# A change to a kernel

A Trainium2 kernel in raw Bass. Each change is traced through the code before it is run; then its result is given, and at the end why.

## The inputs

The reference program's inputs, by name, type and shape:

~~~text
x: float32 [16, 256, 256]
ctx_1024: float32 [16, 120, 256]
L0_attn_norm1_w: float32 [256]
L0_attn_norm2_w: float32 [256]
L0_attn_conv_w: float32 [256, 4]
L0_attn_conv_b: float32 [256]
L0_attn_wq: float32 [256, 256]
L0_attn_wk: float32 [256, 256]
L0_attn_wv: float32 [256, 256]
L0_attn_wb: float32 [256, 16]
L0_attn_wa: float32 [256, 16]
L0_attn_wo: float32 [256, 256]
L0_attn_wg: float32 [256, 691]
L0_attn_wu: float32 [256, 691]
L0_attn_wd: float32 [691, 256]
L0_xattn_Wq: float32 [256, 256]
L0_xattn_bq: float32 [256]
L0_xattn_Wk: float32 [256, 256]
L0_xattn_bk: float32 [256]
L0_xattn_Wv: float32 [256, 256]
L0_xattn_bv: float32 [256]
L0_xattn_Wo: float32 [256, 256]
L0_xattn_bo: float32 [256]
L0_ffn_Wr: float32 [256, 8]
L0_ffn_br: float32 [8]
L0_ffn_W1: float32 [8, 256, 1024]
L0_ffn_b1: float32 [8, 1024]
L0_ffn_W2: float32 [8, 1024, 512]
L0_ffn_b2: float32 [8, 512]
L0_ffn_W3: float32 [8, 512, 256]
L0_ffn_b3: float32 [8, 256]
~~~

## The kernel

This version passes the check below. Parts that the changes do not touch are left out, as marked.

~~~python
import math
from contextlib import ExitStack
from functools import partial
import concourse.bass as bass
from concourse import mybir
F32 = mybir.dt.float32
I32 = mybir.dt.int32
U32 = mybir.dt.uint32
ALU = mybir.AluOpType
ACT = mybir.ActivationFunctionType
AX = mybir.AxisListType.X
P = 128
NB, T, D = 16, 256, 256
G = D // P
J = T // P
JB, TB = J, P
R, Q, V = 8, 4, 4
CHUNKS = TB // R
H, HD = 16, 16
KC = 4
INNER = int(D * 2.7)
IC = -(-INNER // P)
# ... lines 23 to 28 left out
REGION = NTOK + P
# ... lines 30 to 36 left out
def pipeline(eng, count, depth, body, base=0, after=0, between={}):
    first = depth - 1 + (0 if base >= 2 else 2)
    def at(step):
        items = [base + step - d if 0 <= step - d < count else None for d in range(depth)]
        body(*(None if n is None else (n, n % 2, n // 2) for n in items))
    def looped(i, c):
        c += base
        return i * 2 + c, c % 2, i + c // 2
    loops = (count - first - after) // 2
    for step in range(first):
        at(step)
    with eng.Fori(0, loops) as i:
        for u in range(2):
            body(*(looped(i, first + u - d) for d in range(depth)))
    for step in range(first + 2 * loops, count + depth - 1):
        at(step)
        between.get(step, lambda: None)()
# ... lines 54 to 62 left out
def scan_state(arena, sem):
    s = {n: shaped(arena(math.prod(dims)), dims) for n, dims in (
        ("q", (2, TB, HD)), ("k", (2, TB, HD)),
        ("vo", (2, HD, TB)),
        ("gate", (JB, 2, 2, TB)),
        ("nab", (JB, 2, TB)),
        ("S", (2, R, HD, HD)),
        ("kn", (2, R, HD)),
        ("sk", (2, V, HD, HD + 1)),
        ("w", (2, HD)), ("outer", (2, HD, HD)), ("so", (2, Q, HD, HD)))}
# ... lines 73 to 77 left out
def next_keys(nc, s, jb, t, u, n):
    nc.vector.tensor_tensor(s["kn"][:, :, u:u + n], s["k"][:, :, bass.ds(t, n)],
                            s["nab"][:, jb, :, bass.ds(t, n)].rearrange("p h (t o) -> p h t o", o=1).to_broadcast([P, 2, n, HD]),
                            ALU.mult).then_inc(s["kn_done"], 1)
def next_values(nc, s, jb, vo, t, u, n):
    nc.vector.tensor_tensor(s["sk"][:, :, u:u + n, :, HD], vo[:, :, :, bass.ds(t, n)].rearrange("p h d t -> p h t d"),
                            s["gate"][:, jb, :, 0, bass.ds(t, n)].rearrange("p h (t o) -> p h t o", o=1).to_broadcast([P, 2, n, HD]),
# ... lines 85 to 88 left out
def scan_step(nc, dve, s, jb, vo, c, u, last=False):
# ... lines 90 to 93 left out
    keys = jb * (2 * CHUNKS - 1) + c * 2
    values = jb * (4 * CHUNKS - 1) + c * 4
    before, now = s["S"][:, :, (u - 1) % R], s["S"][:, :, u]
    for h in range(2):
        dve.wait_ge(s["S_done"], n(h))
        if h == 0 and u % 4 == 0:
            dve.wait_ge(s["kn_done"], keys + (1 if u or first else 0))
        nc.vector.tensor_tensor(s["sk"][:, h, u % V, :, 0:HD], before[:, h], s["kn"][:, h, u:u + 1].to_broadcast([P, HD, HD]),
                                ALU.mult).then_inc(s["sk_done"], 1)
    for h in range(2):
        dve.wait_ge(s["sk_done"], n(h))
        if h == 0 and u % 2 == 0:
            dve.wait_ge(s["v_done"], values + (max(u // 2, 1) if first else u // 2))
        nc.vector.tensor_reduce(s["w"][:, h], s["sk"][:, h, u % V], AX, ALU.add).then_inc(s["w_done"], 1)
    for h in range(2):
        dve.wait_ge(s["w_done"], n(h))
        nc.vector.tensor_tensor(s["outer"][:, h], s["w"][:, h].rearrange("p (v o) -> p v o", o=1).to_broadcast([P, HD, HD]),
                                s["k"][:, h, bass.ds(t, 1)].to_broadcast([P, HD, HD]), ALU.mult).then_inc(s["outer_done"], 1)
# ... lines 112 to 115 left out
    for h in range(2):
# ... lines 117 to 119 left out
        nc.vector.scalar_tensor_tensor(now[:, h], before[:, h], s["gate"][:, jb, h, 1, bass.ds(t, 1)], s["outer"][:, h],
                                       ALU.mult, ALU.add).then_inc(s["S_done"], 1)
def scan_chunk(nc, dve, s, jb, vo, c, last=False):
    for u in range(R):
        scan_step(nc, dve, s, jb, vo, c, u, last)
def read_out(nc, pool, s, jb, vo, c, z, h):
# ... lines 126 to 131 left out
    nc.gpsimd.tensor_tensor(x, s["S"][:, h, z * Q:(z + 1) * Q],
                            s["q"][:, h, now].rearrange("p t (o d) -> p t o d", o=1).to_broadcast([P, Q, HD, HD]),
                            ALU.mult).then_inc(s["S_read"][h], 1)
    pool.wait_ge(s["S_read"][h], done + 3)
    for f, half in enumerate((8, 4, 2)):
        nc.gpsimd.tensor_tensor(x[:, :, :, 0:half], x[:, :, :, 0:half], x[:, :, :, half:2 * half], ALU.add).then_inc(s["o_fold"][h], 1)
# ... lines 138 to 140 left out
def store_o(sp, s, k, jb, vo):
    for h in range(2):
        sp.wait_ge(s["o_done"][h], 1 + (jb + 1) * (TB // Q))
        sp.dma_start(k["o"][jb, h * (NB // 4):(h + 1) * (NB // 4)].rearrange("m g q (h d) t -> (m g q h) d t", d=HD), vo[:, h]).then_inc(s["o_out"], 16)
def front_and_scan(nc, sem, w, k, s, arena):
    ident = k["ident"]
    with ExitStack() as ctx:
# ... lines 148 to 160 left out
        taps = wkv[:].rearrange("p (c g f) -> p c g f", c=KC, g=G)
        xc = sb("xc", [P, 2, G, 2, TB])
        st = sb("st", [P, 3, G, 2 * TB])
        bst = sb("bst", [48, 2, TB])
        raw_q, raw_k, vo = (sb(n, [P, 2, HD, TB]) for n in ("raw_q", "raw_k", "vo"))
        values = [vo, s["vo"]]
        squares = shaped(arena(HD * TB), (HD, TB))
        lens, roots, rn = shaped(arena(4 * TB), (2, 2, TB)), sb("roots", [P, 2, 2, TB]), sb("rn", [P, 2, 2, TB])
        alpha_bias, len_eps = sb("alpha_bias", [P, 1]), sb("len_eps", [P, 1])
        wk, wv = (wkv[:, i * G * D:(i + 1) * G * D].rearrange("p (g n) -> p g n", g=G) for i in range(2))
        bk, bkp = sb("bk", [P, G]), sb("bkp", [P, G, 2])
        bv, ones = sb("bv", [1, D]), sb("ones", [1, CTX])
        number, bit, parity = sb("number", [P, 1], I32), sb("bit", [P, 1], I32), sb("parity", [P, 2])
        ct, cT = sb("ct", [CTX, 2, D]), sb("cT", [P, 2, G, CTX])
        kE = shaped(arena(2 * G * 2 * CTX), (2, G, 2, CTX))
        vP = sb("vP", [CTX, 2, H // 2, 2, 2 * HD])
        pT = ps("pT", [P, G, 2, TB])
        pp = ps("pp", [P, 4, G, 2 * TB])
        pa = ps("pa", [P, G, 2 * TB])
        pc = ps("pc", [P, G, CTX])
        pk = pa[:, :, 0:CTX]
        pv = ps("pv", [P, D])
        small_in, w_in, zeroed, set_up, n1_scaled, kv_in, taps_done, parity_done, bkp_done, halo_done = (
            sem("f_" + n) for n in ("small_in", "w_in", "zeroed", "set_up", "n1_scaled", "kv_in", "taps_done", "parity_done", "bkp_done", "halo_done"))
        x_in, ct_in, kv_out = ([sem(f"f_{n}{i}") for i in range(2)] for n in ("x_in", "ct_in", "kv_out"))
        out = [sem(f"f_out_{n}") for n in "qkvg"]
        (ss_done, ms_done, rstd_done, xn_done, T_done, tail_done, xT_done, conv_done, xc_done, proj_done, evac_done) = (
            sem("f_" + n) for n in ("ss_done", "ms_done", "rstd_done", "xn_done", "T_done", "tail_done", "xT_done", "conv_done",
                                    "xc_done", "proj_done", "evac_done"))
        raw_in = {n: [sem(f"f_raw_in_{n}{h}") for h in range(2)] for n in "kqv"}
        gate_in = [sem(f"f_gate_in{h}") for h in range(2)]
        gate_done, nab_done, sq_done, fold_done, root_done, rn_done, norm_done = (
            sem("f_" + n) for n in ("gate_done", "nab_done", "sq_done", "fold_done", "root_done", "rn_done",
                                    "norm_done"))
        cT_done, cT_out, k_done, v_done, kE_done, vP_done = (
            sem("f_" + n) for n in ("cT_done", "cT_out", "k_done", "v_done", "kE_done", "vP_done"))
        M = NB // 2
        NSMALL, NW = 4, 5
        SETUPS = 12
        TAPS = KC * G
        block = ctx.enter_context(nc.Block())
        @block.sync
        def _(sp):
            def load_rows(jb):
                def load(a):
                    n, s, m = a
                    if since(n, 2):
                        sp.wait_ge(xn_done, (n - 1) * 2)
                    sp.dma_start(xt[:, s], w["x"].rearrange("(m q) (j p) f -> j m p q f", q=2, p=P)[jb, bass.ds(n - jb * M, 1)]
                                 .rearrange("m p q f -> p (m q) f")).then_inc(x_in[s], 16)
                pipeline(sp, M, 1, load, base=jb * M)
# ... lines 212 to 225 stand in the diff
            load_rows(1)
            sp.wait_ge(conv_done, 2 * M * TAPS)
            for t, name in ((wk, "Wk"), (wv, "Wv")):
                sp.dma_start(t, w["L0_xattn_" + name].rearrange("(g p) n -> p g n", p=P)).then_inc(kv_in, 16)
            def contexts(a, b, c):
                if a:
                    n, slot, m = a
                    if since(n, 2):
                        sp.wait_ge(cT_done, n - 1)
                    sp.dma_start(ct[:, slot], w["ctx_1024"][bass.ds(n, 1)].rearrange("o c f -> c (o f)")).then_inc(ct_in[slot], 16)
                if c:
                    n, slot, m = c
                    sp.wait_ge(kE_done, (n + 1) * 2 * G)
                    sp.dma_start(k["kE"][bass.ds(n, 1)].rearrange("o p x -> p (o x)"), kE[:, slot].rearrange("p g a c -> p (g a c)")).then_inc(kv_out[slot], 16)
                    sp.wait_ge(vP_done, (n + 1) * 2)
                    sp.dma_start(k["vP"][bass.ds(n, 1)].rearrange("o p x -> p (o x)"), vP[:, slot].rearrange("c h a d -> c (h a d)")).then_inc(kv_out[slot], 16)
            pipeline(sp, NB, 3, contexts)
            for h in range(2):
                load_raw(1, h)
            for i in range(2):
                sp.wait_ge(kv_out[i], 32 * (NB // 2))
            store_o(sp, s, k, 0, values[0])
            sp.wait_ge(s["o_out"], 32)
        @block.gpsimd
        def _(pool):
            nc.gpsimd.memset(wba[:], 0.0).then_inc(set_up, 1)
            nc.gpsimd.memset(ident[:], 0.0).then_inc(zeroed, 1)
            nc.gpsimd.memset(k["exponent"][:], -0.5).then_inc(set_up, 1)
            nc.gpsimd.memset(k["eps"][:, 0], D * RMS_EPS).then_inc(set_up, 1)
            nc.gpsimd.memset(k["eps"][:, 1], LN_EPS).then_inc(set_up, 1)
            nc.gpsimd.memset(xT[:], 0.0).then_inc(set_up, 1)
            nc.gpsimd.memset(alpha_bias[:], GATE_BIAS).then_inc(set_up, 1)
            nc.gpsimd.memset(len_eps[:], RMS_EPS).then_inc(set_up, 1)
            nc.gpsimd.memset(ones[:], 1.0).then_inc(set_up, 1)
            nc.gpsimd.memset(vP[:], 0.0).then_inc(set_up, 1)
            nc.gpsimd.iota(number[:], [[0, 1]], base=0, channel_multiplier=1).then_inc(set_up, 1)
            nc.gpsimd.memset(s["S"][:, :, R - 1], 0.0).then_inc(set_up, 1)
            pool.wait_ge(zeroed, 1)
            nc.gpsimd.affine_select(out=ident[:], in_=ident[:], compare_op=ALU.not_equal, fill=1.0, base=0,
                                    pattern=[[-1, P]], channel_multiplier=1).then_inc(set_up, 1)
            pool.wait_ge(set_up, SETUPS)
            def inverse_rms(a):
                if a:
                    n, slot, m = a
                    pool.wait_ge(ss_done, (n + 1) * 2)
                    nc.gpsimd.tensor_tensor(ms[:, slot], ss[:, slot], k["eps"][:, 0], ALU.add).then_inc(ms_done, 1)
                    pool.wait_ge(ms_done, n + 1)
                    nc.gpsimd.tensor_tensor(rstd[:, slot], ms[:, slot], k["exponent"][:], ALU.pow).then_inc(rstd_done, 1)
            pipeline(pool, M, 1, inverse_rms)
            for h in range(2):
                pool.sem_inc(s["S_read"][h], 2)
                pool.sem_inc(s["o_done"][h], 1)
            pool.wait_ge(norm_done, 4)
            def outputs(c):
                for z in range(R // Q):
                    for h in range(2):
                        read_out(nc, pool, s, 0, values[0], c, z, h)
            for a in range(2):
                inverse_rms((M + a, a, M // 2))
                outputs(a)
            with pool.Fori(0, M // 2 - 1) as i:
                for u in range(2):
                    inverse_rms((i * 2 + (M + 2 + u), u, i + (M // 2 + 1)))
                    outputs(i * 2 + (2 + u))
            with pool.Fori(M, CHUNKS) as c:
                outputs(c)
        @block.vector
        def _(dve):
            dve.wait_ge(set_up, SETUPS)
            nc.vector.tensor_scalar(bit[:], number[:], HD.bit_length() - 1, 1, ALU.logical_shift_right, ALU.bitwise_and).then_inc(parity_done, 1)
            dve.wait_ge(parity_done, 1)
            nc.vector.tensor_copy(parity[:, 1:2], bit[:]).then_inc(parity_done, 1)
            dve.wait_ge(parity_done, 2)
            nc.vector.tensor_scalar(parity[:, 0:1], parity[:, 1:2], -1.0, 1.0, ALU.mult, ALU.add).then_inc(parity_done, 1)
            dve.wait_ge(small_in, 16 * NSMALL)
            nc.vector.tensor_scalar(n1[:], n1[:], float(D) ** 0.5, None, ALU.mult).then_inc(n1_scaled, 1)
            def step(a, b):
                if a:
                    n, slot, m = a
                    dve.wait_ge(rstd_done, n + 1)
                    if since(n, 2):
                        dve.wait_ge(T_done, n - 1)
                    for q in range(2):
                        nc.vector.tensor_scalar(xn[:, slot, q], xt[:, slot, q], rstd[:, slot, q:q + 1], None, ALU.mult).then_inc(xn_done, 1)
                if b:
                    n, slot, m = b
                    dve.wait_ge(xT_done, (n + 1) * G)
                    if since(n, 1):
                        dve.wait_ge(xc_done, n)
                    for c in range(KC):
                        for g in range(G):
                            src = xT[:, slot, g, :, c:c + TB]
                            if c == 0:
                                ins = nc.vector.tensor_scalar(acc[:, g], src, cw[:, g, 0:1], cb[:, g:g + 1], ALU.mult, ALU.add)
                            else:
                                dve.wait_ge(conv_done, n * TAPS + ((c - 1) * G + g + 1))
                                ins = nc.vector.scalar_tensor_tensor(acc[:, g], src, cw[:, g, c:c + 1], acc[:, g], ALU.mult, ALU.add)
                            ins.then_inc(conv_done, 1)
            def lengths(jb, h):
                p = jb * 2 + h
                def gates():
# ... lines 327 to 334 stand in the diff
                    for half in (8, 4, 2, 1):
                        if half < 8:
                            dve.wait_ge(fold_done, folds)
                        dst = squares[:, 0:half] if half > 1 else lens[:, h, i:i + 1]
                        nc.vector.tensor_tensor(dst, squares[:, 0:half], squares[:, half:2 * half], ALU.add).then_inc(fold_done, 1)
# ... lines 340 to 358 stand in the diff
                nc.vector.tensor_scalar(bkp[:, g], parity[:], bk[:, g:g + 1], None, ALU.mult).then_inc(bkp_done, 1)
# ... lines 360 to 369 stand in the diff
            dve.wait_ge(nab_done, 2)
            dve.wait_ge(norm_done, 4)
            scan_start(nc, s, 0, values[0])
            scan_chunk(nc, dve, s, 0, values[0], 0)
            with dve.Fori(1, CHUNKS - 2) as c:
                scan_chunk(nc, dve, s, 0, values[0], c)
            for h in range(2):
                parts = list(lengths(1, h))
                for u in range(R):
                    scan_step(nc, dve, s, 0, values[0], CHUNKS - 2 + h, u, last=h == 1)
                    if u % 2:
                        parts.pop(0)()
            dve.wait_ge(s["S_done"], 2 + 2 * TB)
            for h in range(2):
                normalise(1, h, 0)
            for h in range(2):
                dve.wait_ge(s["S_read"][h], 2 + TB // Q)
                normalise(1, h, 1)
            for h in range(2):
                dve.wait_ge(raw_in["v"][h], 32)
            dve.wait_ge(nab_done, 4)
            dve.wait_ge(norm_done, 8)
            scan_start(nc, s, 1, values[1])
        @block.scalar
        def _(act):
            with nc.allow_non_contiguous_dma(reason="small vectors"):
                act.dma_start(n1[:], column(w["L0_attn_norm1_w"])).then_inc(small_in, 16)
                act.dma_start(cb[:], column(w["L0_attn_conv_b"])).then_inc(small_in, 16)
                for g in range(G):
                    act.dma_start(cw[:, g], w["L0_attn_conv_w"][g * P:(g + 1) * P, :]).then_inc(small_in, 16)
                act.wait_ge(small_in, 16 * NSMALL)
                for i, name in enumerate(("L0_attn_wq", "L0_attn_wk", "L0_attn_wv")):
                    act.dma_start(wqkv[:, i], w[name].rearrange("(g p) n -> p g n", p=P)).then_inc(w_in, 16)
                act.wait_ge(set_up, 1)
                act.dma_start(wba[:, :, 0:H], w["L0_attn_wb"].rearrange("(g p) n -> p g n", p=P)).then_inc(w_in, 16)
                act.dma_start(wba[:, :, 32:32 + H], w["L0_attn_wa"].rearrange("(g p) n -> p g n", p=P)).then_inc(w_in, 16)
                act.dma_start(bk[:], column(w["L0_xattn_bk"])).then_inc(small_in, 16)
                act.dma_start(bv[:], row(w["L0_xattn_bv"], 1)).then_inc(small_in, 16)
            act.wait_ge(n1_scaled, 1)
            act.wait_ge(set_up, SETUPS)
            for c in range(KC):
                for g in range(G):
                    nc.scalar.activation(taps[:, c, g], ident[:], ACT.Copy, scale=cw[:, g, c:c + 1]).then_inc(taps_done, 1)
            def step(jb, a, b, c):
                if a:
                    n, slot, m = a
                    act.wait_ge(x_in[slot], m * 16 + 16)
                    if since(n, 2):
                        act.wait_ge(T_done, n - 1)
                    for q in range(2):
                        nc.scalar.activation(xn[:, slot, q], xt[:, slot, q], ACT.Square, accum_out=ss[:, slot, q:q + 1]).then_inc(ss_done, 1)
                if c:
# ... lines 422 to 437 left out
                if c:
                    projected(jb, c, 1)
                if a:
                    n, slot, m = a
                    act.wait_ge(T_done, n + 1)
                    if since(n, 2):
                        act.wait_ge(conv_done, (n - 1) * TAPS)
                    pair = bass.ds(n - jb * M, 1)
                    if jb:
                        nc.scalar.activation(xT[:, slot, :, :, 0:KC - 1], tail[:, pair].rearrange("p m g q t -> p (m g) q t"), ACT.Copy).then_inc(halo_done, 1)
                    for g in range(G):
                        nc.scalar.activation(xT[:, slot, g, :, KC - 1:], pT[:, g], ACT.Copy, scale=n1[:, g:g + 1]).then_inc(xT_done, 1)
                        if not jb:
                            nc.scalar.activation(tail[:, pair, g].rearrange("p m q t -> p (m q) t"), pT[:, g, :, TB - KC + 1:], ACT.Copy,
                                                 scale=n1[:, g:g + 1]).then_inc(tail_done, 1)
                if c:
                    projected(jb, c, 2)
                    gates(jb, c)
            def projected(jb, c, i):
                n, slot, m = c
                act.wait_ge(proj_done, n * 4 + (i + 1))
                if since(n, 1):
                    act.wait_ge(out[i], n * 16)
                nc.scalar.activation(st[:, i], pp[:, i], ACT.Copy).then_inc(evac_done, 1)
                act.wait_ge(evac_done, n * 4 + (i + 1))
                act.dma_start(k["qkv"][jb, i, bass.ds(n - jb * M, 1)].rearrange("m g q p t -> p (m g q) t"),
                              st[:, i].rearrange("p g (q t) -> p (g q) t", q=2)).then_inc(out[i], 16)
            def gates(jb, c):
                n, slot, m = c
                act.wait_ge(proj_done, n * 4 + 4)
                if since(n, 1):
                    act.wait_ge(out[3], n * 64)
                nc.scalar.activation(bst[:].rearrange("p q t -> p (q t)"), pp[0:48, 3, 0], ACT.Copy).then_inc(evac_done, 1)
                act.wait_ge(evac_done, n * 4 + 4)
                for i in range(2):
                    for g in range(G):
                        act.dma_start(k["gates"][jb, i, bass.ds(n - jb * M, 1), g].rearrange("m q h t -> h (m q) t"),
                                      bst[32 * i + g * H // G:32 * i + (g + 1) * H // G]).then_inc(out[3], 16)
            def lengths(jb, h):
                p = jb * 2 + h
                def gates():
                    act.wait_ge(gate_in[h], 32 * (jb + 1))
                    beta, alpha = (s["gate"][:, jb, h, i] for i in range(2))
                    nc.scalar.activation(beta, beta, ACT.Sigmoid).then_inc(gate_done, 1)
                    nc.scalar.activation(alpha, alpha, ACT.Sigmoid, bias=alpha_bias[:, 0:1]).then_inc(gate_done, 1)
                def square(i):
                    name, src = (("k", raw_k), ("q", raw_q))[i]
                    act.wait_ge(raw_in[name][h], 16 * (jb + 1))
                    if p or i:
                        act.wait_ge(fold_done, (p * 2 + i) * 4)
                    nc.scalar.activation(squares[:], src[:, h], ACT.Square).then_inc(sq_done, 1)
# ... lines 489 to 501 stand in the diff
            def keys_values(a, b):
                if a:
                    n, slot, m = a
                    act.wait_ge(cT_done, n + 1)
                    if since(n, 2):
                        act.wait_ge(v_done, n - 1)
                    nc.scalar.activation(cT[:, slot], pc[:], ACT.Copy).then_inc(cT_out, 1)
                if b:
                    n, slot, m = b
                    act.wait_ge(k_done, n + 1)
                    if since(n, 2):
                        act.wait_ge(kv_out[slot], m * 32)
                    for g in range(G):
                        for p in range(2):
                            nc.scalar.activation(kE[:, slot, g, p], pk[:, g], ACT.Identity, bias=bkp[:, g, p:p + 1],
                                                 scale=parity[:, p:p + 1]).then_inc(kE_done, 1)
                    act.wait_ge(v_done, n + 1)
                    for p in range(2):
                        nc.scalar.activation(vP[:, slot, :, p, p * HD:(p + 1) * HD],
                                             pv[0:CTX].rearrange("c (h p d) -> c h p d", p=2, d=HD)[:, :, p], ACT.Copy).then_inc(vP_done, 1)
            pipeline(act, NB, 2, keys_values)
            for h in range(2):
                for part in lengths(1, h):
                    part()
        @block.tensor
        def _(pe):
            pe.wait_ge(set_up, SETUPS)
            def step(jb, a, b, c_):
                if c_:
                    projections(c_, (0, 1), jb)
                if a:
                    n, slot, m = a
                    pe.wait_ge(xn_done, (n + 1) * 2)
                    if since(n, 1):
                        pe.wait_ge(xT_done, n * G)
                        if not jb:
                            pe.wait_ge(tail_done, n * G)
                    for q in range(2):
                        for g in range(G):
                            ins = nc.tensor.transpose(pT[:, g, q], xn[:, slot, q, g * P:(g + 1) * P], ident[:])
                    ins.then_inc(T_done, 1)
                if b and jb:
                    n, slot, m = b
                    pe.wait_ge(xT_done, (n + 1) * G)
                    if isinstance(n, int) and n == M:
                        pe.wait_ge(taps_done, TAPS)
                    if isinstance(n, int) and n == M:
                        pe.wait_ge(conv_done, M * TAPS)
                    else:
                        pe.wait_ge(xc_done, M + (n - M) * G)
                    for g in range(G):
# ... lines 553 to 575 left out
            pipeline(pe, M, 3, partial(step, 0))
            pe.wait_ge(tail_done, M * G)
            pipeline(pe, M, 3, partial(step, 1), base=M)
# ... lines 579 to 604 left out
            pipeline(pe, NB, 2, keys_values)
def scan_and_post(nc, sem, w, k, s, arena):
    ident, before, ones, total = k["ident"], k["before"], k["ones"], k["total"]
    SCALE = HD ** -0.5
    M, STAGES = NB // 2, "abfcde"
# ... lines 610 to 613 left out
    with ExitStack() as ctx:
# ... lines 615 to 625 left out
        gate, prod = sb("gate", [P, 2, 2 * P]), sb("prod", [P, IC, 2 * P])
        st6, mv, ve, rs = sb("st6", [P, 2, 6]), sb("mv", [P, 2, 2]), sb("ve", [P, 2]), sb("rs", [P, 2])
        kE, vP = sb("kE", [P, 2, G, 2, CTX]), sb("vP", [CTX, 2, H // 2, 2, 2 * HD])
# ... lines 629 to 638 left out
        py = ps("py", [P, 2, D])
# ... lines 640 to 653 left out
        (x1T_done, x1T_out, xb_done, q_done, q_out, score_done, max_done, exp_done, rec_done, norm_done) = (
            sem("p_" + n) for n in ("x1T_done", "x1T_out", "xb_done", "q_done", "q_out", "score_done", "max_done", "exp_done",
                                    "rec_done", "norm_done"))
# ... lines 657 to 675 left out
        def late(jb, n):
            return n >= M if isinstance(n, int) else jb
# ... lines 678 to 693 left out
        def _(sp):
# ... lines 695 to 709 left out
            def load(jb, step):
                on, a, b, f, c, d, e = at(jb, step)
                if "d" in on:
                    if since(d, 1):
                        sp.wait_ge(pv_done, d)
                    sp.dma_start(vP[:].rearrange("c q h a d -> c q (h a d)"),
                                 k["vP"].rearrange("(m q) c x -> m c q x", q=2)[bass.ds(d - M * late(jb, d), 1)].rearrange("m c q x -> c (m q) x")).then_inc(v_in, 16)
                if "a" in on:
# ... lines 718 to 722 left out
                    sp.dma_start(oT[:].rearrange("p g (q t) -> p (g q) t", q=2),
                                 k["o"][late(jb, a), bass.ds(a - M * late(jb, a), 1)].rearrange("m g q p t -> p (m g q) t")).then_inc(o_in, 16)
                if "c" in on:
                    if since(c, 1):
                        sp.wait_ge(score_done, c * HALVES)
                    sp.dma_start(kE[:].rearrange("p q g a c -> p q (g a c)"),
                                 k["kE"].rearrange("(m q) p x -> m p q x", q=2)[bass.ds(c - M * late(jb, c), 1)].rearrange("m p q x -> p (m q) x")).then_inc(k_in, 16)
                if "a" in on:
                    if since(a, 1):
                        sp.wait_ge(xh_done, a)
                    sp.dma_start(xt[:], w["x"].rearrange("(m q) (j p) f -> j m p q f", q=2, p=P)[late(jb, a), bass.ds(a - M * late(jb, a), 1)]
# ... lines 734 to 817 left out
        def _(dve):
# ... lines 819 to 827 left out
            def gated(b, i):
# ... lines 829 to 832 left out
                nc.vector.tensor_tensor(prod[0:c, i], gu(i)[0:c, 1], gate[0:c, i % 2], ALU.mult).then_inc(prod_done, 1)
# ... lines 834 to 858 left out
            def inverse_sums(n, q):
                dve.wait_ge(exp_done, n * HALVES + 2 * (q + 1))
                if since(n, 1):
                    dve.wait_ge(norm_done, n * 2 + q - 1)
                nc.vector.reciprocal(rc[:, q], sm[:, q]).then_inc(rec_done, 1)
            def normalise(n, q):
                dve.wait_ge(rec_done, n * 2 + (q + 1))
                nc.vector.tensor_tensor(pr[:, q], pr[:, q], rc[:, q].rearrange("p (h o) -> p h o", o=1).to_broadcast([P, H, CTX]),
                                        ALU.mult).then_inc(norm_done, 1)
# ... lines 868 to 911 left out
            def step(jb, step):
# ... lines 913 to 921 left out
                if "d" in on and late(jb, d):
                    normalise(d, 1)
# ... lines 924 to 943 left out
                if "c" in on:
                    inverse_sums(c, 0)
                    if late(jb, c):
                        normalise(c, 0)
# ... lines 948 to 984 left out
        def _(act):
# ... lines 986 to 1003 left out
                                               accum_out=sm[:, x // 2, head:head + 1])
                ins.then_inc(exp_done, 1)
            def normalise(n, q):
                act.wait_ge(rec_done, n * 2 + (q + 1))
                for head in range(H):
                    ins = nc.scalar.activation(pr[:, q, head], pr[:, q, head], ACT.Copy, scale=rc[:, q, head:head + 1])
                ins.then_inc(norm_done, 1)
            def silu(b, i):
                c = width(i)
                act.wait_ge(gu_done, b * IC + (i + 1))
                if since(b, 1) or i >= 2:
                    act.wait_ge(prod_done, b * IC + (i - 1))
                nc.scalar.activation(gate[0:c, i % 2], gu(i)[0:c, 0], ACT.Silu).then_inc(gate_done, 1)
            def copied(n, done, out, used, dst, src):
                act.wait_ge(done, n + 1)
                if since(n, 1):
                    act.wait_ge(used[0], n * used[1])
                nc.scalar.activation(dst, src, ACT.Copy).then_inc(out, 1)
            def squares(a):
                act.wait_ge(h_done, a + 1)
                if since(a, 1):
                    act.wait_ge(T_done, a)
                for q in range(2):
                    nc.scalar.activation(hn[:, q], h[:, q], ACT.Square, accum_out=ss[:, q:q + 1]).then_inc(ss_done, 1)
            def normed(a):
                act.wait_ge(rstd_done, a + 1)
                for q in range(2):
                    nc.scalar.activation(hn[:, q], h[:, q], ACT.Copy, scale=rstd[:, q:q + 1]).then_inc(hn_done, 1)
            def step(jb, step):
                on, a, b, f, c, d, e = at(jb, step)
                if "c" in on:
                    copied(c, x1T_done, x1T_out, (q_done, 1), x1T[:], pT[:])
                if "d" in on:
                    probabilities(d, (0, 1))
                if "c" in on:
                    act.wait_ge(q_done, c + 1)
                    if since(c, 1):
                        act.wait_ge(score_done, c * HALVES)
                    for g in range(G):
                        nc.scalar.activation(qT[:, g], pq[:, g], ACT.Identity, bias=bq[:, g:g + 1], scale=SCALE).then_inc(q_out, 1)
                if "d" in on:
                    probabilities(d, range(2, 8))
                if "c" in on:
                    exponential(c, 0)
                    exponential(c, 1)
                if "d" in on:
                    copied(d, pv_done, pv_out, (att_done, 1), aT[:], pq[:])
                if "c" in on:
                    exponential(c, 2)
                if "b" in on:
                    act.wait_ge(xh_done, b + 1)
                    if "f" in on or since(f, 1):
# ... lines 1056 to 1061 stand in the diff
                if "b" in on:
                    silu(b, 0)
                    silu(b, 1)
                if "a" in on:
                    normed(a)
                if "b" in on:
                    silu(b, 2)
                    silu(b, 3)
                if "d" in on:
                    copied(d, x2T_done, x2T_out, (logit_done, 1), x2T[:], pT[:])
                if "b" in on:
                    silu(b, 4)
                    silu(b, 5)
                if "a" in on:
                    act.wait_ge(T_done, a + 1)
                    if "b" in on or since(b, 1):
                        act.wait_ge(gu_done, (b + 1 if "b" in on else b) * IC)
# ... lines 1079 to 1086 stand in the diff
            pe.wait_ge(w_in, 16 * NW)
            pe.wait_ge(set_up, 9)
            def transposed(dst, src, done):
                for q in range(2):
                    for g in range(G):
                        ins = nc.tensor.transpose(dst[:, g, q * P:(q + 1) * P], src[:, q, g * P:(g + 1) * P], ident[:])
                ins.then_inc(done, 1)
            def by_rows(dst, rows, wt, done):
                for q in range(2):
                    for g in range(G):
                        ins = nc.tensor.matmul(dst[:, q], rows[:, g, q * P:(q + 1) * P], wt[:, g], start=(g == 0), stop=(g == G - 1))
                ins.then_inc(done, 1)
            def gate_up(b, i):
                c = width(i)
                if i == 0:
                    pe.wait_ge(hT_done, (b + 1) * G)
                if i == 4:
                    pe.wait_ge(prod_done, b * IC + 2)
                for which, wt in enumerate((wg, wu)):
                    for g in range(G):
                        ins = nc.tensor.matmul(gu(i)[0:c, which], wt[:, g, i * P:i * P + c], hT[:, g], start=(g == 0), stop=(g == G - 1))
                ins.then_inc(gu_done, 1)
            def down(f, q):
                if q == 0:
                    pe.wait_ge(prod_done, (f + 1) * IC)
                    if since(f, 1):
                        pe.wait_ge(r_done, f)
                for i in range(IC):
                    c = width(i)
                    ins = nc.tensor.matmul(py[:, q], prod[0:c, i, q * P:(q + 1) * P], wd[0:c, i], start=(i == 0), stop=(i == IC - 1))
                ins.then_inc(down_done, 1)
            def queries(c):
                pe.wait_ge(x1T_out, c + 1)
                for go in range(G):
                    for g in range(G):
                        ins = nc.tensor.matmul(pq[:, go], wq[:, g, go * P:(go + 1) * P], x1T[:, g], start=(g == 0), stop=(g == G - 1))
                ins.then_inc(q_done, 1)
            def score(c, x):
                q = x // 2
                if x == 0:
                    pe.wait_ge(q_out, (c + 1) * G)
                    pe.wait_ge(k_in, c * 16 + 16)
                if x >= 2:
                    pe.wait_ge(exp_done, c * HALVES + (x - 1))
                for g in range(G):
                    for i in range(2):
                        group = x % 2 * 2 + i
                        rows = slice(32 * group, 32 * group + 32)
                        ins = nc.tensor.matmul(pX[:, x % 2, i, g * 2 * CTX:(g + 1) * 2 * CTX], qT[rows, g, q * P:(q + 1) * P],
                                               kE[rows, q, g].rearrange("p a c -> p (a c)"), start=True, stop=True)
                ins.then_inc(score_done, 1)
            def probabilities(d, some):
                for j in some:
                    q, x = j // 4, j % 4
                    if x == 0:
                        pe.wait_ge(norm_done, d * 2 + (q + 1))
# ... lines 1143 to 1147 left out
            def values(d):
# ... lines 1149 to 1167 left out
            def step(jb, step):
# ... lines 1169 to 1188 left out
                if "c" in on:
                    queries(c)
# ... lines 1191 to 1208 left out
                if "d" in on:
                    values(d)
# ... lines 1211 to 1248 left out
def load_expert(sp, w, k, e):
    wt, w_in = k["wt"], k["w_in"]
    C1, C2 = F1 // P, F2 // P
    at = lambda part, first, n: wt[:, e % WBUFS * WROW + WPARTS[part] + first:e % WBUFS * WROW + WPARTS[part] + first + n]
# ... lines 1253 to 1258 left out
    for i, (dst, src, c) in enumerate(pieces):
        if e * WDMAS + i:
            sp.wait_ge(w_in, 16 * (e * WDMAS + i))
        sp.dma_start(dst if c is None else dst.rearrange("p (c n) -> p c n", c=c), src).then_inc(w_in, 16)
def dispatch(nc, sem, w, k):
# ... lines 1264 to 1266 left out
    with ExitStack() as ctx:
        sb = lambda n, s, d=F32: ctx.enter_context(nc.sbuf_tensor("d_" + n, s, d))
        sums = ctx.enter_context(nc.psum_tensor("d_sums", [P, NE], F32))
# ... lines 1270 to 1280 left out
        def close(eng, some):
            eng.wait_ge(ends, 2)
            for e in some:
                after = eng.value_load(row_end[0:1, e:e + 1], min_val=0, max_val=NE * REGION - P)
                eng.dma_start(k["routed"][bass.ds(after, P), :], k["empty"][:]).then_inc(k["empty_out"], 16)
# ... lines 1286 to 1293 left out
        def _(pe):
            nc.tensor.matmul(sums[:], ones[:], total[:, 0], start=True, stop=True).then_inc(counted, 1)
        @block.vector
        def _(dve):
            over = lambda x: x.rearrange("p (o e) -> p o e", o=1).to_broadcast([P, SLOTS, NE])
            dve.wait_ge(counted, 1)
            nc.vector.tensor_copy(row_end[:], sums[:]).then_inc(ends, 1)
            nc.vector.tensor_tensor(tokens[:], sums[:], row_start[:], ALU.subtract).then_inc(ends, 1)
# ... lines 1302 to 1309 left out
            while d < NE:
                dve.wait_ge(tables, m)
                src, dst = upto[(m - 3) % 2], upto[(m - 2) % 2]
                nc.vector.tensor_tensor(dst[:, NE:], src[:, NE:], src[:, NE - d:2 * NE - d], ALU.add).then_inc(tables, 1)
# ... lines 1314 to 1342 left out
def experts(nc, sem, w, k, out):
# ... lines 1344 to 1346 left out
    with ExitStack() as ctx:
# ... lines 1348 to 1367 left out
        py = ps("py", [P, D])
# ... lines 1369 to 1388 left out
        def _(pool):
# ... lines 1390 to 1409 left out
            pipeline(pool, SLOTS, 2, step)
# ... lines 1411 to 1413 left out
        def _(dve):
# ... lines 1415 to 1453 left out
            pipeline(dve, SLOTS, 2, step)
        @block.scalar
        def _(act):
# ... lines 1457 to 1480 left out
            pipeline(act, SLOTS, 2, step, after=2)
        @block.tensor
        def _(pe):
# ... lines 1484 to 1542 left out
            pipeline(pe, SLOTS, 2, step)
# ... lines 1544 to 1548 left out
def build(nc, w, out):
    k = {
        "qkv": nc.dram_tensor("qkv", (JB, 3, NB // 2, G, 2, P, TB), F32, kind="Internal").ap(),
        "gates": nc.dram_tensor("gates", (JB, 2, NB // 2, G, 2, H // G, TB), F32, kind="Internal").ap(),
        "o": nc.dram_tensor("o", (JB, NB // 2, G, 2, P, TB), F32, kind="Internal").ap(),
        "kE": nc.dram_tensor("kE", (NB, P, G * 2 * CTX), F32, kind="Internal").ap(),
        "vP": nc.dram_tensor("vP", (NB, CTX, H * 2 * HD), F32, kind="Internal").ap(),
        "routed": nc.dram_tensor("routed", (NE * REGION + P, XROW), F32, kind="Internal").ap(),
    }
    with ExitStack() as ctx:
        sb = lambda n, s, d=F32: ctx.enter_context(nc.sbuf_tensor(n, s, d))
        sem = lambda n: ctx.enter_context(nc.semaphore(n))
# ... lines 1561 to 1564 left out
        k["before"] = sb("before", [P, P])
# ... lines 1566 to 1600 left out
~~~

## The check

Each version is built for the chip and then run in the instruction-level simulator with its race detector on. The run must end, and the outputs must be finite and agree with the reference within bounds. A version can fail by a data race, a semaphore race, a deadlock, NaN or inf, wrong values, a read of memory that it has not written, or a refusal by the build. The simulator fills memory that was never written with NaN and refuses most reads of bytes that still belong to an earlier tile. The race detector takes semaphore waits and drains, with what follows from them, as order. Queue order serves between TensorE's matmuls and transposes, except in the row-tile case below; on another engine it does not order a compute instruction's write after an earlier compute instruction's read, whatever the distance. It also counts as data races, when nothing orders them, two engines on one PSUM bank and 32-partition quadrant, reads included; two matmuls from different row tiles of one tiling mode into one bank and quadrant; and two Pool instructions in which different Q7 cores both read or both write the same 16 partitions, the cores being counted from each operand's start partition. A wait on an engine's compute instruction covers its earlier compute instructions. Most reads of SBUF or PSUM bytes last written under another tensor's name are refused, padding included.

## Change 1, to the kernel above

~~~diff
--- before.py
+++ after.py
@@ -212,14 +212,16 @@
             def load_raw(jb, h):
                 pairs = M * jb + M // 2 * (h + 1)
                 half = lambda x: x[h * (M // 2):(h + 1) * (M // 2)]
-                sp.wait_ge(out[3], 64 * pairs)
-                for i in range(2):
-                    sp.dma_start(s["gate"][:, jb, h, i], half(k["gates"][jb, i]).rearrange("m g q h t -> (m g q h) t")).then_inc(gate_in[h], 16)
                 if jb:
                     sp.wait_ge(norm_done, 4 * jb)
-                for i, name, dst in ((1, "k", raw_k), (0, "q", raw_q), (2, "v", values[jb])):
-                    sp.wait_ge(out[i], 16 * pairs)
-                    sp.dma_start(dst[:, h], half(k["qkv"][jb, i]).rearrange("m g q (h d) t -> (m g q h) d t", d=HD)).then_inc(raw_in[name][h], 16)
+                for i, name, dst in ((1, "k", raw_k), (0, "q", raw_q), (3, None, None), (2, "v", values[jb])):
+                    if i == 3:
+                        sp.wait_ge(out[i], 64 * pairs)
+                        for x in range(2):
+                            sp.dma_start(s["gate"][:, jb, h, x], half(k["gates"][jb, x]).rearrange("m g q h t -> (m g q h) t")).then_inc(gate_in[h], 16)
+                    else:
+                        sp.wait_ge(out[i], 16 * pairs)
+                        sp.dma_start(dst[:, h], half(k["qkv"][jb, i]).rearrange("m g q (h d) t -> (m g q h) d t", d=HD)).then_inc(raw_in[name][h], 16)
             load_rows(0)
             for h in range(2):
                 load_raw(0, h)
@@ -327,8 +329,6 @@
                     dve.wait_ge(gate_done, 2 * (p + 1))
                     beta, alpha = (s["gate"][:, jb, h, i] for i in range(2))
                     nc.vector.scalar_tensor_tensor(s["nab"][:, jb, h], beta, -1.0, alpha, ALU.mult, ALU.mult).then_inc(nab_done, 1)
-                    if jb:
-                        dve.wait_ge(norm_done, 4)
                 def sums(i):
                     folds = (p * 2 + i) * 4
                     dve.wait_ge(sq_done, p * 2 + i + 1)
@@ -340,19 +340,18 @@
                         folds += 1
                 def inverse():
                     dve.wait_ge(root_done, p + 1)
+                    if jb:
+                        dve.wait_ge(norm_done, 4)
                     nc.vector.reciprocal(rn[:, h], roots[:, h]).then_inc(rn_done, 1)
-                return gates, partial(sums, 0), partial(sums, 1), inverse
+                return partial(sums, 0), partial(sums, 1), inverse, gates
             def normalise(jb, h, i):
                 dst, src, name = ((s["k"], raw_k, "k"), (s["q"], raw_q, "q"))[i]
                 dve.wait_ge(raw_in[name][h], 16 * (jb + 1))
                 dve.wait_ge(rn_done, jb * 2 + h + 1)
                 nc.vector.tensor_tensor(dst[:, h], src[:, h].rearrange("p d t -> p t d"),
                                         rn[:, h, i].rearrange("p (t o) -> p t o", o=1).to_broadcast([P, TB, HD]), ALU.mult).then_inc(norm_done, 1)
-            gates, keys, queries, inverse = lengths(0, 0)
-            def first_set():
-                gates()
-                keys()
-            pipeline(dve, M, 2, step, between={M - 1: first_set, M: queries})
+            keys, queries, inverse, gates = lengths(0, 0)
+            pipeline(dve, M, 2, step, between={M - 1: keys, M: queries})
             dve.wait_ge(small_in, 16 * (NSMALL + 2))
             dve.wait_ge(parity_done, 3)
             for g in range(G):
@@ -360,10 +359,14 @@
             inverse()
             for i in range(2):
                 normalise(0, 0, i)
-            for part in lengths(0, 1):
-                part()
+            gates()
+            keys, queries, inverse, gates = lengths(0, 1)
+            keys()
+            queries()
+            inverse()
             for i in range(2):
                 normalise(0, 1, i)
+            gates()
             dve.sem_inc(s["S_done"], 2)
             for h in range(2):
                 dve.wait_ge(raw_in["v"][h], 16)
@@ -489,13 +492,10 @@
                 def root():
                     act.wait_ge(fold_done, (p + 1) * 8)
                     nc.scalar.activation(roots[:, h], lens[:, h], ACT.Sqrt, bias=len_eps[:, 0:1]).then_inc(root_done, 1)
-                return gates, partial(square, 0), partial(square, 1), root
-            gate_0, keys, queries, root = lengths(0, 0)
-            def first_set():
-                gate_0()
-                keys()
-            pipeline(act, M, 3, partial(step, 0), after=2, between={M - 2: first_set, M - 1: queries, M: root})
-            for part in lengths(0, 1):
+                return partial(square, 0), partial(square, 1), root, gates
+            keys, queries, root, set_gates = lengths(0, 0)
+            pipeline(act, M, 3, partial(step, 0), after=2, between={M - 2: keys, M - 1: queries, M: root})
+            for part in (*lengths(0, 1), set_gates):
                 part()
             pipeline(act, M, 3, partial(step, 1), base=M)
             act.wait_ge(bkp_done, G)
@@ -1056,6 +1056,8 @@
                         act.wait_ge(r_done, f + 1 if "f" in on else f)
                     nc.scalar.activation(kept[:], xh[:], ACT.Copy).then_inc(kept_done, 1)
                 if "c" in on:
+                    if not late(jb, c):
+                        normalise(c, 0)
                     exponential(c, 3)
                 if "a" in on:
                     squares(a)
@@ -1079,8 +1081,7 @@
                     for g in range(G):
                         nc.scalar.activation(hT[:, g], pm[:, g], ACT.Copy, scale=n2[:, g:g + 1]).then_inc(hT_done, 1)
                 if "c" in on and not late(jb, c):
-                    for q in range(2):
-                        normalise(c, q)
+                    normalise(c, 1)
             steps(act, step)
         @block.tensor
         def _(pe):
~~~

### Trace

1. Hunks in order.
- SP `load_raw`: the gate DMAs move from first to between q and v. This touches `out[3]`, `gate_in`, `s["gate"]`, `raw_in`.
- DVE `gates`: loses its `norm_done` wait, which moves into `inverse` before the write of `rn`.
- DVE `lengths`: now returns sums 0, sums 1, inverse, gates. The between table holds only `keys` and `queries`.
- DVE after the pipeline: `gates()` runs after the normalisations of (0,0), and again after those of (0,1).
- ACT `lengths`: now returns square 0, square 1, root, gates. The gates of (0,0), as `set_gates`, are run at the end of `(*lengths(0, 1), set_gates)`.
- ACT post stage: `normalise(c, 0)` moves before `exponential(c, 3)`, and `normalise(c, 1)` stays at the end. This touches `pr`, `rc`, `rec_done`, `norm_done`.

2. SP loads. NB = 16, so M = 8. `load_raw(0, 0)` has pairs = 4: k waits `out[1]` for 64, q waits `out[0]` for 64, gates wait `out[3]` for 256, v waits `out[2]` for 64. ACT issues pair n's four gate DMAs (2 x G = 4, 64 counts) in `gates(jb, c)` after its three projection stores. Does SP then hold back anything that ACT needs for those? SP has finished `load_rows(0)` before `load_raw(0, 0)`, so the rows are already issued. Pair 3 is stored at step 5 of ACT's pipeline. For h = 1, pairs = 8 and the last item is stored at step 9. The DMAs therefore do get issued, and each `gate_in[h]` gets 32, as `act.wait_ge(gate_in[h], 32 * (jb + 1))` asks.

3. Between positions. ACT: depth 3, first = 4, loops = (8 - 4 - 2) // 2 = 1, so the plain steps are 6 to 9, and M-2 = 6, M-1 = 7, M = 8 are all met. DVE: depth 2, first = 3, loops = 2, plain steps 7 and 8, and M-1 = 7, M = 8 are met. No part is dropped by the table.

4. Progress through (0,0). ACT after step 6 runs `square(0)`: p = 0, i = 0, no fold wait, `sq_done` = 1. DVE after step 7 runs `sums(0)`, four increments over `half in (8, 4, 2, 1)`, `fold_done` = 4. ACT after step 7 runs `square(1)`, which waits `fold_done` for 4. DVE step 7 needs ACT's Square of item 7 and xT of item 6; ACT issues both by step 7, before that wait. So this is met and `sq_done` = 2. DVE after step 8 runs `sums(1)`, `fold_done` = 8. ACT's `root` after step 8 waits (0 + 1) * 8 = 8, met, and `root_done` = 1. ACT then finishes step 9.

5. DVE continues: the bkp multiplications, then `inverse()`, waiting `root_done` for 1, which is met. `normalise(0, 0, i)` twice needs k and q of h = 0 (loaded) and `rn_done` = 1. `norm_done` is 2. Next comes `gates()` of (0,0): `dve.wait_ge(gate_done, 2 * (p + 1))` with p = 0, that is 2. Who has incremented `gate_done` by now? Only ACT's `gates` does:
`nc.scalar.activation(beta, beta, ACT.Sigmoid).then_inc(gate_done, 1)` and the alpha line. In the new ACT order nothing has called it inside the pipeline.

6. ACT after the pipeline runs the tuple: `square(0)`, `square(1)`, `root`, `gates` of (0,1), then `set_gates` of (0,0).
- `square(0)`, p = 1: raw k of h = 1 at 16, `fold_done` for (2 + 0) * 4 = 8. Met, `sq_done` = 3.
- `square(1)`, p = 1, i = 1: `act.wait_ge(fold_done, (p * 2 + i) * 4)` asks for 12.
Where do folds 9 to 12 come from? From DVE's `keys()` of `lengths(0, 1)`, which stands after `gates()` in the DVE text.

7. Is the cycle closed? DVE stands at `gate_done` >= 2 with `gate_done` = 0 and `fold_done` = 8. ACT stands at `fold_done` >= 12, and both of its callers of `gate_done` lie behind that wait. Each engine issues its own stream in order, so neither wait can be passed. Could another increment rescue it? `fold_done` is incremented only in `sums` in the printed lines, and its constants (8 for the first root, 16 for the second) match four per call. `gate_done` is raised only by the two Sigmoid lines. Neither name goes to a second block, for both are created in `front_and_scan`. SP cannot break it either, as it increments neither. The cycle does not depend on timing.

8. A second fault lies behind it. ACT's gates for h = 1 come before those for h = 0, while DVE's first `gates()` accepts a count of 2 and reads `s["gate"][:, 0, 0]`. Even if the cycle were absent, the count of 2 would be supplied by h = 1's sigmoids, and the h = 0 read would race with the in-place sigmoid. It is not reached.

9. The moved `norm_done` wait for jb = 1. `rn[:, h]` of block 0 is read by the four `normalise(0, ...)` calls, and `inverse` now waits `norm_done` for 4 before writing `rn`. The `gates` write `s["nab"][:, 1, h]` is a separate jb slice and does not need that wait. This move is sound.

10. ACT post stage. `normalise(c, 0)` waits `rec_done` for 2c + 1. DVE's `inverse_sums(c, 0)` needs `exp_done` at c * HALVES + 2, supplied by `exponential(c, 0)` and `exponential(c, 1)`, both issued earlier in the ACT step. `pr[:, 0]` is filled by those two; `exponential(c, 3)` belongs to q = 1. The order of `norm_done`, q = 0 then q = 1, is kept. What DVE does just before `inverse_sums` is partly left out, so nothing is claimed about it.

11. Weighing. The front stage stops on every schedule: DVE on `gate_done` >= 2, ACT on `fold_done` >= 12. It comes before the gate read race and long before the post stage. No earlier race was found in the moved loads. The forecast is a deadlock in the simulator.

Verdict before the run: it deadlocks (chance of passing: 2 in 100).

### Result

The version deadlocked.

~~~text
DeadlockException: Deadlock detected!
simulate(): machine quiescent with 22 timeline(s) still parked — deadlock:
  core 0 I-1021: parked on SemWait { wait: SyncWait { sync_type: semaphore, id: 155, ant_name: Some("f_gate_done"), wait_mode: sem_ge_imm, wait_value: Some(2), wait_reg: None }, receive_overhead_ns: 7 }
  core 0 I-14615: parked on SemWait { wait: SyncWait { sync_type: semaphore, id: 139, ant_name: Some("f_xn_done"), wait_mode: sem_ge_reg, wait_value: None, wait_reg: Some("SP_tmp_112") }, receive_overhead_ns: 0 }
  core 0 I-2365: parked on SemWait { wait: SyncWait { sync_type: semaphore, id: 158, ant_name: Some("f_fold_done"), wait_mode: sem_ge_imm, wait_value: Some(12), wait_reg: None }, receive_overhead_ns: 8 }
[cut]
~~~

## Trying a fix

Steps 6 and 7 found this: DVE is parked on `f_gate_done` at 2 and ACT on `f_fold_done` at 12, with `set_gates` behind `square(1)` of (0,1). `set_gates` must precede `lengths(0, 1)`; that also cures step 8's order. The message is cut.

~~~diff
--- before.py
+++ after.py
@@ -496,5 +496,5 @@
             keys, queries, root, set_gates = lengths(0, 0)
             pipeline(act, M, 3, partial(step, 0), after=2, between={M - 2: keys, M - 1: queries, M: root})
-            for part in (*lengths(0, 1), set_gates):
+            for part in (set_gates, *lengths(0, 1)):
                 part()
             pipeline(act, M, 3, partial(step, 1), base=M)
~~~

ACT needs only `gate_in[0]` at 32 before it raises `gate_done` to 2. DVE can then pass `gates()` and supply folds 9 to 12, and the second gate pair brings 4. Counts now follow the order of the halves. No allocation changes. The main risk is the post stage: `normalise(c, 0)` now stands before `exponential(c, 3)` and `squares(a)`, and likely waits in left-out DVE lines could close another cycle there. The front stage looks sound, so passing is more likely than not. Chance of passing: 79 in 100.

The patched version passed the check.

The run confirms that the new order completes and passes in the simulator; the patched version was not run on a chip. The patch cures the fault with no wait added or weakened. It gives up one part of the change: the Sigmoids of the two halves no longer stand together on ACT, since the second half's squares and `root` come between. No run tested the moved loads or the post stage alone.

## Why change 1 failed

The rule comes from the code: each engine's stream waits in its own order, so a producer must raise a count before it waits for what the consumer issues only after taking that count. The Trainium skill's page on debugging hangs lists an unsatisfiable set of semaphore waits as a cause of kernel hangs, so a chip would hang too (not run there). Before the change both engines ran `gates` first in each half.

The trace in hindsight. Steps 5 to 7 decided it, and they hold. The message prints the awaited values; the values reached come from the code. The recount agrees: after their loops ACT's plain steps are 6 to 9 and DVE's are 7 and 8, and the folds of block 0 are to run 4, 8, 12, 16.

Step 8's second fault was never reached (not run). The patched version does not have it, because `set_gates` comes first there.

The pass shows no fault in the simulator from the later gate loads (step 2), the moved `norm_done` wait (step 9) or the earlier `normalise(c, 0)` (step 10), though no run tested them alone. Step 10 claimed nothing about the left-out DVE lines, as it said.

SP's park on `f_xn_done` is likely a consequence: `load_rows(1)` needs counts beyond the 16 of DVE's first pipeline, and the call that brings them is left out.

To carry over. When parts of a two-engine handshake are reordered, write both engines' new call orders side by side and check that each wait's increments are issued before any wait of the producer that needs what the waiting engine issues after it. Where a wait on a shared count stands for one item, check also that the count is raised in the order in which the items are consumed.
